# A change to a kernel

A Trainium2 kernel in raw Bass. Each change is traced through the code before it is run; then its result is given, and at the end why.

## The inputs

From the reference program:

~~~python
kernel_name = 'mk_lm_tower_d2_tok_ids1024_r4_1f51e0'
~~~

The reference program's inputs, by name, type and shape:

~~~text
x: int32 [64, 256]
L0_tok_consts: float32 [8]
L0_tok_W: float32 [256, 56]
L0_tok_b: float32 [256]
L0_ffn_w_gate: float32 [768, 256]
L0_ffn_w_up: float32 [768, 256]
L0_ffn_w_down: float32 [256, 768]
L1_attn_Wq: float32 [256, 256]
L1_attn_Wk: float32 [256, 256]
L1_attn_Wv: float32 [256, 256]
L1_attn_Wo: float32 [256, 256]
L1_attn_w_score: float32 [16]
L1_ffn_W_r: float32 [256, 256]
L1_ffn_W_k: float32 [256, 256]
L1_ffn_W_v: float32 [256, 256]
L1_ffn_mu_r: float32 [256]
L1_ffn_mu_k: float32 [256]
~~~

## The kernel

This version passes the check below. Parts that the changes do not touch are left out, as marked.

~~~python
from contextlib import ExitStack
import numpy as np
import concourse.bass as bass
from concourse import mybir
ALU = mybir.AluOpType
ACT = mybir.ActivationFunctionType
AX = mybir.AxisListType
F32 = mybir.dt.float32
F16 = mybir.dt.float16
BF16 = mybir.dt.bfloat16
I32 = mybir.dt.int32
I16 = mybir.dt.int16
U16 = mybir.dt.uint16
RMAX = bass.bass_isa.ReduceOp.max
P = 128
NB, T, D, H = 64, 256, 256, 16
HD = D // H
KT = T // P
NTILE = NB * KT
DH = D // P
FF = 768
FT = FF // P
# ... lines 23 to 26 left out
EPS = 1e-5
# ... lines 28 to 30 left out
class At:
    def __init__(self, off, j=None, trips=0):
        self.off, self.j, self.trips = off, j, trips
    def plus(self, k):
        return At(self.off + k, self.j, self.trips)
    def count(self, per=1, extra=0):
        fixed = per * self.off + extra
        return fixed if self.j is None else self.j * (2 * per) + fixed
    def half(self, per=1, extra=0):
        fixed = per * (self.off // 2) + extra
        return fixed if self.j is None else self.j * per + fixed
# ... lines 42 to 48 left out
def wait(eng, sem, value, most=None):
    if isinstance(value, int):
        if most is not None:
            value = min(value, most)
        if value <= 0:
            return
    eng.wait_ge(sem, value)
def over_batches(eng, body, first, last, counters=()):
# ... lines 57 to 72 left out
class Steps:
    def __init__(self, eng, sem, waited=None):
        self.eng, self.sem, self.waited, self.n, self.j, self.per = eng, sem, waited, 0, None, 0
    def after(self, ins):
# ... lines 77 to 82 stand in the diff
        self.start = self.n
    def batch_ends(self):
# ... lines 85 to 102 left out
def setup_phase(nc, sem, G, ids, consts, w_tok, b_tok, ffn_w, l1_w, mu_r, mu_k, w_score):
    with ExitStack() as own:
        def tmp(name, shape, dt=F32):
            return own.enter_context(nc.sbuf_tensor(name, shape, dt))
# ... lines 107 to 122 left out
        const_ready, dve_step, turned, act_ev, dve_ev = (
# ... lines 124 to 141 left out
        for i, dst in enumerate(G.l1_wT):
            jobs.append(([l1_nat[i][:, o, h * P:(h + 1) * P] for h in range(DH) for o in range(DH)],
                         ("copy", flat(dst[:]))))
        for i, (hi, lo) in enumerate(G.ffn_wT):
            if i < 2:
                src = [ffn_nat[i][:, t * D + h * P:t * D + (h + 1) * P] for h in range(DH) for t in range(FT)]
            else:
                src = [ffn_nat[i][:, o * FF + t * P:o * FF + (t + 1) * P] for t in range(FT) for o in range(DH)]
# ... lines 150 to 153 left out
        with nc.Block() as block:
# ... lines 155 to 235 left out
            def _(dve):
# ... lines 237 to 312 left out
                steps.after(v.tensor_scalar(G.mu_k1[:], G.mu_k[:], -1.0, 1.0, ALU.mult, ALU.add))
def newton_rsqrt(steps, v, y, t, var):
    steps.after(v.tensor_scalar(t.bitcast(I32), var.bitcast(I32), 1, None, ALU.logical_shift_right))
    steps.after(v.tensor_scalar(y.bitcast(I32), t.bitcast(I32), -1.0, float(0x5F3759DF), ALU.mult, ALU.add))
    for _ in range(3):
# ... lines 318 to 337 stand in the diff
            return own.enter_context(nc.sbuf_tensor("a0_" + name, shape, dt))
        feat = tmp("feat", [P, 2, KT * 64])
        featT = tmp("featT", [RAW + 1, KT, P])
        h0 = tmp("h0", [P, 2, KT, D])
        h1 = tmp("h1", [P, 2, KT, D])
        xv = tmp("xv", [P, 2, KT, H, 32])
        qn = tmp("qn", [P, 2, KT, H, 4, HD], F16)
        kn = tmp("kn", [P, 2, KT, H, 4, HD], F16)
        qk = tmp("qk", [P, 2, 4, T], F16)
        e = tmp("e", [P, 4, 2, 384])
        oT = tmp("oT", [P, 2, T])
        an = tmp("an", [P, KT, 8, HD])
# ... lines 350 to 357 stand in the diff
        psO = own.enter_context(nc.psum_tensor("a0ps_values", [P, 2, T], F32))
# ... lines 359 to 367 stand in the diff
            def _(sp):
                def load(at):
                    wait(sp, S["featT_turned"], at.count(1, -1))
                    sp.dma_start(feat[:, at.slot, :], at.of(G.feats)).then_inc(S[f"feat_in{at.slot}"], 16)
                def store(at):
                    wait(sp, S["h1_ready"], at.count(1, 1))
                    sp.dma_start(at.of(G.h1), h1[:, at.slot].rearrange("p k d -> p (k d)")).then_inc(S[f"h1_out{at.slot}"], 16)
# ... lines 375 to 386 stand in the diff
                    sp.wait_ge(S[f"xT_out{i}"], 16 * NB // 2)
            @block.gpsimd
            def _(pool):
                g = nc.gpsimd
# ... lines 391 to 407 stand in the diff
            @block.tensor
# ... lines 409 to 432 stand in the diff
                            for kt in range(KT):
                                hd = 4 * g + 2 * pr
                                ins = turn(psQ[:, g % 2, half + pr, kt * P:(kt + 1) * P],
                                           src[:, at.slot, kt, hd:hd + 2].rearrange("p h q d -> p (h q d)"), G.ident16[:])
                    ins.then_inc(S["qk_turned"], 1)
                def scores(at, g):
                    wait(pe, S["qk_ready"], at.count(G4, g + 1))
                    for pr in range(2):
                        n = 2 * g + pr
                        wait(pe, S["exp_ready"], at.count(PR, n - 1))
# ... lines 443 to 451 left out
                        ins.then_inc(S["scored"], 1)
                def values(at, g):
                    wait(pe, S["exp_ready"], at.count(PR, 2 * g + 2))
                    if g % 2 == 0:
                        wait(pe, S["oT_ready"], at.count(2, g // 2))
                    for part in range(2):
                        for h in range(4):
                            ee = e[:, (2 * g + h // 2) % 4, h % 2, :]
                            out = psO[32 * h:32 * h + 32, g % 2, P * part:T]
                            ins = mm(out, xv[:, at.slot, part, 4 * g + h, :], ee[:, 256 * part:256 + P * part],
                                     start=part == 0 and g % 2 == 0, stop=True, skip_group_check=True)
# ... lines 463 to 473 stand in the diff
                    ins.then_inc(S["back_turned"], 1)
                def x2_turned(at):
                    wait(pe, S["x2_ready"], at.count(1, 1))
                    wait(pe, S["back_used"], at.count(2, 3), 2 * NB)
                    for dh in range(DH):
                        for kt in range(KT):
                            ins = turn(psM[:, dh, kt * P:(kt + 1) * P], x2[:, at.slot, kt, dh * P:(dh + 1) * P], G.ident[:])
                    ins.then_inc(S["xT_turned"], 1)
# ... lines 482 to 515 stand in the diff
            @block.scalar
            def _(act):
                a = nc.scalar
                def feats_copied(at):
                    wait(act, S["featT_turned"], at.count(1, 1))
                    wait(act, S["h0_summed"], at.count(1))
                    a.copy(featT[:], psM[0:RAW + 1, :, 0:P]).then_inc(S["featT_ready"], 1)
                def h0_copied(at):
                    wait(act, S["h0_summed"], at.count(1, 1))
                    wait(act, S["h1_ready"], at.count(1, -1))
                    a.copy(h0[:, at.slot], psM[:]).then_inc(S["h0_ready"], 1)
# ... lines 527 to 537 stand in the diff
                        wait(act, S["scored"], at.count(PR, n + 1))
                        wait(act, S["valued"], at.count(G4, g - 1))
                        a.activation(e[:, n % 4], psS[:, 2 * pr:2 * pr + 2, 0:384], ACT.Exp,
                                     scale=ATT_SCALE).then_inc(S["exp_ready"], 1)
                def xT_copied(at):
                    wait(act, S["xT_turned"], at.count(1, 1))
                    wait(act, S[f"xT_out{at.slot}"], at.half(16))
# ... lines 545 to 589 stand in the diff
                    v.tensor_copy(oT[:], psO[:]).then_inc(S["oT_ready"], 1)
                def added(at, half):
                    wait(dve, S["back_turned"], at.count(2, half + 1))
                    heads = psM[:].rearrange("p k (h d) -> p k h d", d=32)
                    cols = slice(half * P, (half + 1) * P)
                    steps.after(v.reciprocal(rec[:], heads[:, :, :, HD]))
                    v.tensor_tensor(an[:], heads[:, :, :, 0:HD], rec[:].unsqueeze(3).broadcast_to([P, KT, 8, HD]),
                                    ALU.mult).then_inc(S["back_used"], 1)
                    wait(dve, S["back_used"], at.count(2, half + 1))
                    if half == 0:
                        wait(dve, S[f"h1_out{at.slot}"], at.half(16))
                    ins = v.tensor_tensor(h1[:, at.slot, :, cols], an[:].rearrange("p k h d -> p k (h d)"),
                                          h0[:, at.slot, :, cols], ALU.add)
                    if half == 0:
                        steps.after(ins)
# ... lines 605 to 647 stand in the diff
    steps.after(v.tensor_scalar(s, m, 1.0 / 32767.0, 1e-12, ALU.mult, ALU.max))
# ... lines 649 to 657 left out
def gate_phase(nc, sem, G):
    with ExitStack() as own:
        def tmp(name, shape, dt=F32):
            return own.enter_context(nc.sbuf_tensor("g_" + name, shape, dt))
# ... lines 662 to 667 left out
        S = {n: sem("g_" + n) for n in ("x_in0", "x_in1", "xi_ready", "hi_ready", "lo_ready", "summed", "gate_ready",
                                        "amax_step", "xhl_out0", "xhl_out1", "gate_out0", "gate_out1", "dve_step",
                                        "amax_ready", "amax_all")}
        with nc.Block() as block:
            @block.sync
            def _(sp):
                def load(at):
                    wait(sp, S["xi_ready"], at.count(1, -1))
                    sp.dma_start(x[:, at.slot, :], at.of(G.xT)).then_inc(S[f"x_in{at.slot}"], 16)
                def body(at):
                    if at.j is not None or at.off + 2 < NB:
                        load(at.plus(2))
                    wait(sp, S["lo_ready"], at.count(1, 1))
                    sp.dma_start(at.of(G.xhl), xhl[:, at.slot].rearrange("p a b c -> p (a b c)")).then_inc(S[f"xhl_out{at.slot}"], 16)
                    wait(sp, S["gate_ready"], at.count(3, 3))
                    sp.dma_start(at.of(G.gate), gate[:, at.slot]).then_inc(S[f"gate_out{at.slot}"], 16)
# ... lines 684 to 691 left out
                def body(at):
                    wait(pe, S["lo_ready"], at.count(1, 1))
                    wait(pe, S["gate_ready"], at.count(3, -3))
                    banks = ps[:, 4 * at.slot:4 * at.slot + 3].rearrange("p b t q -> p (b t) q")
                    u = at.slot
                    ffn_products(nc.tensor.matmul, banks, *G.ffn_wT[0], xhl[:, u, 0], xhl[:, u, 1]).then_inc(S["summed"], 1)
# ... lines 698 to 718 left out
            def _(dve):
                v = nc.vector
                steps = Steps(dve, S["dve_step"])
# ... lines 722 to 728 left out
                def low(at):
                    wait(dve, S["hi_ready"], at.count(1, 1))
                    wait(dve, S["xi_ready"], at.count(1, 1))
                    wait(dve, S["summed"], at.count(1, -1))
                    wait(dve, S[f"xhl_out{at.slot}"], at.half(16))
                    v.tensor_tensor(xhl[:, at.slot, 1].rearrange("p a b -> p (a b)"), xi[:],
                                    xhl[:, at.slot, 0].rearrange("p a b -> p (a b)"), ALU.subtract).then_inc(S["lo_ready"], 1)
# ... lines 736 to 746 left out
                v.tensor_copy(amax[:, 1:2], amax[:, 0:1]).then_inc(S["amax_ready"], 1)
# ... lines 748 to 752 left out
def silu_phase(nc, sem, G):
    with ExitStack() as own:
        def tmp(name, shape, dt=F32):
            return own.enter_context(nc.sbuf_tensor("s_" + name, shape, dt))
# ... lines 757 to 766 left out
        S = {n: sem("s_" + n) for n in ("x_in0", "x_in1", "gate_in0", "gate_in1", "scale_ready", "summed", "up_used",
                                        "gi_ready", "sig_ready", "sq_ready", "gs_ready", "gs_used", "gs_out0", "gs_out1",
                                        "dve_step", "amax_ready", "amax_all", "amax_fixed")}
        with nc.Block() as block:
            @block.sync
            def _(sp):
                def load(at):
                    wait(sp, S["summed"], at.count(1, -1))
                    sp.dma_start(xhl[:, at.slot].rearrange("p a b c -> p (a b c)"), at.of(G.xhl)).then_inc(S[f"x_in{at.slot}"], 16)
                    wait(sp, S["gi_ready"], at.count(1, -1))
                    sp.dma_start(gate[:, at.slot], at.of(G.gate)).then_inc(S[f"gate_in{at.slot}"], 16)
                def body(at):
                    if at.j is not None or at.off + 2 < NB:
                        load(at.plus(2))
                    wait(sp, S["gs_ready"], at.count(1, 1))
                    sp.dma_start(at.of(G.gs), gs[:, at.slot]).then_inc(S[f"gs_out{at.slot}"], 16)
# ... lines 783 to 789 left out
                def body(at):
                    u = at.slot
                    pe.wait_ge(S[f"x_in{u}"], at.half(16, 16))
                    wait(pe, S["up_used"], at.count(1, -1))
                    banks = ps[:, 4 * u:4 * u + 3].rearrange("p b t q -> p (b t) q")
                    ffn_products(nc.tensor.matmul, banks, *G.ffn_wT[1], xhl[:, u, 0], xhl[:, u, 1]).then_inc(S["summed"], 1)
# ... lines 796 to 812 left out
                steps = Steps(dve, S["dve_step"])
# ... lines 814 to 838 left out
                v.tensor_copy(amax[:, 1, 1:2], amax[:, 1, 0:1]).then_inc(S["amax_ready"], 1)
# ... lines 840 to 846 left out
def prod_phase(nc, sem, G):
    with ExitStack() as own:
        def tmp(name, shape, dt=F32):
            return own.enter_context(nc.sbuf_tensor("p_" + name, shape, dt))
# ... lines 851 to 860 left out
        S = {n: sem("p_" + n) for n in ("x_in0", "x_in1", "gs_in0", "gs_in1", "scale_ready", "summed", "ui_ready",
                                        "gi_ready", "prod_ready", "prod_out0", "prod_out1", "dve_step", "amax_ready",
                                        "amax_all")}
        with nc.Block() as block:
            @block.sync
            def _(sp):
                def load(at):
                    wait(sp, S["summed"], at.count(1, -1))
                    sp.dma_start(xhl[:, at.slot].rearrange("p a b c -> p (a b c)"), at.of(G.xhl)).then_inc(S[f"x_in{at.slot}"], 16)
                    wait(sp, S["gi_ready"], at.count(1, -1))
                    sp.dma_start(gs[:, at.slot], at.of(G.gs)).then_inc(S[f"gs_in{at.slot}"], 16)
                def body(at):
                    if at.j is not None or at.off + 2 < NB:
                        load(at.plus(2))
                    wait(sp, S["prod_ready"], at.count(1, 1))
                    sp.dma_start(at.of(G.prod), prod[:, at.slot]).then_inc(S[f"prod_out{at.slot}"], 16)
# ... lines 877 to 883 left out
                def body(at):
                    u = at.slot
                    pe.wait_ge(S[f"x_in{u}"], at.half(16, 16))
                    wait(pe, S["ui_ready"], at.count(3, -3))
                    banks = ps[:, 4 * u:4 * u + 3].rearrange("p b t q -> p (b t) q")
                    ffn_products(nc.tensor.matmul, banks, *G.ffn_wT[1], xhl[:, u, 0], xhl[:, u, 1]).then_inc(S["summed"], 1)
# ... lines 890 to 893 left out
                def body(at):
                    u = at.slot
                    wait(act, S["summed"], at.count(1, 1))
                    wait(act, S["prod_ready"], at.count(1, -1))
                    for b in range(3):
                        nc.scalar.activation(ui[:, u, b * 512:(b + 1) * 512], ps[:, 4 * u + b].rearrange("p t q -> p (t q)"),
                                             ACT.Copy, scale=unscale[:]).then_inc(S["ui_ready"], 1)
# ... lines 901 to 904 left out
                steps = Steps(dve, S["dve_step"])
# ... lines 906 to 925 left out
                v.tensor_copy(amax[:, 1:2], amax[:, 0:1]).then_inc(S["amax_ready"], 1)
# ... lines 927 to 931 left out
def down_phase(nc, sem, G):
    with ExitStack() as own:
        def tmp(name, shape, dt=F32):
            return own.enter_context(nc.sbuf_tensor("d_" + name, shape, dt))
# ... lines 936 to 939 left out
        h1 = tmp("h1", [P, 2, KT, D])
        h2 = tmp("h2", [P, 2, KT, D])
        x3 = tmp("x3", [P, KT, D])
# ... lines 943 to 945 left out
        rest = tmp("rest", [P, KT, 2 * D])
# ... lines 947 to 954 stand in the diff
        psKV = own.enter_context(nc.psum_tensor("dps_kv", [P, KT, 2 * D], F32))
        psQ = own.enter_context(nc.psum_tensor("dps_q", [P, DH, T], F32))
        psC = own.enter_context(nc.psum_tensor("dps_scores", [P, 512], F32))
        S = {n: sem("d_" + n) for n in (
            "prod_in0", "prod_in1", "h1_in0", "h1_in1", "scale_ready", "oi_ready", "hi_ready", "lo_ready", "summed",
            "h2_ready", "x3_ready", "x3_turned", "xT_ready", "kv_summed", "q_summed", "part0_ready", "rest_ready",
            "part1_ready", "part2_ready", "q_ready", "kw_ready", "sc_ready", "sc_turned", "scT_ready", "h2_out0",
            "h2_out1", "q_out0", "q_out1", "kv_out0", "kv_out1", "sc_out0", "sc_out1", "dve_step", "dve_waited")}
        with nc.Block() as block:
            @block.sync
            def _(sp):
                def load(at):
                    u = at.slot
                    wait(sp, S["oi_ready"], at.count(1, -1))
                    sp.dma_start(prod[:, u], at.of(G.prod)).then_inc(S[f"prod_in{u}"], 16)
                    wait(sp, S["h2_ready"], at.count(1, -1))
                    sp.dma_start(h1[:, u].rearrange("p k d -> p (k d)"), at.of(G.h1)).then_inc(S[f"h1_in{u}"], 16)
# ... lines 972 to 981 left out
                def body(at):
                    if at.j is not None or at.off + 2 < NB:
                        load(at.plus(2))
                    if at.j is not None or at.off > 0:
                        store(at.plus(-1))
# ... lines 987 to 994 left out
            def _(pe):
                mm, turn = nc.tensor.matmul, nc.tensor.transpose
                def down(at):
# ... lines 998 to 1031 left out
                def scores_turned(at):
                    wait(pe, S["sc_ready"], at.count(1, 1))
                    wait(pe, S["scT_ready"], at.count(1))
                    for kt in range(KT):
                        ins = turn(psC[0:H, kt * P:(kt + 1) * P], sc[:, kt, :], G.ident[:])
# ... lines 1037 to 1046 stand in the diff
                x3_turned(At(NB - 1))
                projections(At(NB - 1))
                scores_turned(At(NB - 1))
            @block.scalar
            def _(act):
                a = nc.scalar
                def high(at):
                    wait(act, S["oi_ready"], at.count(1, 1))
                    wait(act, S["summed"], at.count(1, -1))
                    a.copy(ohl[:, at.slot, 0].rearrange("p a b -> p (a b)"), oi[:]).then_inc(S["hi_ready"], 1)
# ... lines 1057 to 1064 left out
                def parts(at):
                    u = at.slot
                    wait(act, S["kv_summed"], at.count(1, 1))
                    wait(act, S[f"kv_out{u}"], at.half(16))
                    a.copy(kv[:, u, :, 0, :], psKV[:]).then_inc(S["part0_ready"], 1)
                    wait(act, S["rest_ready"], at.count(1, 1))
                    a.copy(kv[:, u, :, 1, :], rest[:]).then_inc(S["part1_ready"], 1)
# ... lines 1072 to 1075 left out
                def body(at):
                    has_last = at.j is not None or at.off > 0
# ... lines 1078 to 1092 left out
            def _(dve):
                v = nc.vector
                steps = Steps(dve, S["dve_step"], S["dve_waited"])
# ... lines 1096 to 1105 left out
                def low(at):
                    wait(dve, S["hi_ready"], at.count(1, 1))
                    wait(dve, S["summed"], at.count(1, -1))
                    wait(dve, S["oi_ready"], at.count(1, 1))
                    v.tensor_tensor(ohl[:, at.slot, 1].rearrange("p a b -> p (a b)"), oi[:],
                                    ohl[:, at.slot, 0].rearrange("p a b -> p (a b)"), ALU.subtract).then_inc(S["lo_ready"], 1)
                def residual(at):
                    u = at.slot
                    wait(dve, S["summed"], at.count(1, 1))
                    dve.wait_ge(S[f"h1_in{u}"], at.half(16, 16))
                    wait(dve, S[f"h2_out{u}"], at.half(16))
# ... lines 1117 to 1124 stand in the diff
                    wait(dve, S["part2_ready"], at.count(1))
                    v.tensor_tensor(rest[:], psKV[:], kv[:, at.slot, :, 0, :], ALU.subtract).then_inc(S["rest_ready"], 1)
                    w = G.w_score[:].unsqueeze(1).broadcast_to([P, H, HD])
                    for kt in range(KT):
                        ins = v.tensor_tensor(kw[:, kt].rearrange("p (h d) -> p h d", d=HD),
# ... lines 1130 to 1149 left out
def topk_phase(nc, sem, G):
    R = NB * H // P
    with ExitStack() as own:
        def tmp(name, shape, dt=F32):
            return own.enter_context(nc.sbuf_tensor("t_" + name, shape, dt))
# ... lines 1155 to 1162 left out
        S = {n: sem("t_" + n) for n in ("sc_in", "rank_ready", "turned", "copied", "dve_step")}
        with nc.Block() as block:
# ... lines 1165 to 1169 left out
            def _(dve):
                v = nc.vector
                steps = Steps(dve, S["dve_step"])
                steps.after(v.memset(ones[:], 1.0))
                dve.wait_ge(S["sc_in"], 16)
                for r in range(R):
                    src = sc[:, r, :]
                    for _ in range(TOPK // 8):
                        steps.after(v.max(best[:], src))
                        steps.after(v.match_replace(work[:], best[:], src, -3e38))
                        src = work[:]
# ... lines 1181 to 1200 left out
def attn1_phase(nc, sem, G, out):
    with ExitStack() as own:
        def tmp(name, shape, dt=F32):
            return own.enter_context(nc.sbuf_tensor("b_" + name, shape, dt))
        kv = tmp("kv", [P, 2, KT, 3, 2 * D], BF16)
        qT = tmp("qT", [P, 2, DH, T])
        h2 = tmp("h2", [P, 2, KT, D])
# ... lines 1208 to 1217 left out
        h3 = tmp("h3", [P, 2, KT, D])
        x4 = tmp("x4", [P, KT, D])
# ... lines 1220 to 1222 left out
        th = tmp("th", [P, KT, D])
        kr = tmp("kr", [P, DH, T])
# ... lines 1225 to 1232 stand in the diff
        psO = own.enter_context(nc.psum_tensor("bps_out", [P, 2, T], F32))
        psM = own.enter_context(nc.psum_tensor("bps_misc", [P, 2, T], F32))
        psF = own.enter_context(nc.psum_tensor("bps_ffn", [P, 2, T], F32))
        S = {n: sem("b_" + n) for n in (
# ... lines 1237 to 1240 left out
            "rv_summed", "rv_ready", "res_ready", "out0", "out1", "dve_step", "dve_waited", "init")}
        with nc.Block() as block:
            @block.sync
            def _(sp):
                def load(at):
# ... lines 1246 to 1257 left out
                def body(at):
                    if at.j is not None or at.off + 2 < NB:
                        load(at.plus(2))
                    if at.j is not None or at.off > 0:
                        store(at.plus(-1))
# ... lines 1263 to 1269 left out
            def _(pe):
# ... lines 1271 to 1323 left out
                def values(at, half):
# ... lines 1325 to 1331 left out
                def back(at, half):
# ... lines 1333 to 1379 left out
                def body(at):
                    last, this, nxt = at.plus(-1), at, at.plus(1)
                    if at.j is not None:
                        has_last = has_this = has_next = True
                    else:
                        has_last, has_this, has_next = at.off > 0, at.off < NB, at.off + 1 < NB
# ... lines 1386 to 1429 left out
            def _(act):
                a = nc.scalar
                def kept_values(at):
# ... lines 1433 to 1435 left out
                    src = psV[:, 0:D].rearrange("p (s h d) -> p s h d", s=8, h=2)
# ... lines 1437 to 1447 left out
                def oT_copied(at, half):
                    wait(act, S["valued"], at.count(2, half + 1))
                    wait(act, S["back_turned"], at.count(2, half - 1))
                    a.copy(oT[:, 2 * half:2 * half + 2], psO[:]).then_inc(S["oT_ready"], 1)
# ... lines 1452 to 1473 left out
                def body(at):
                    last, this, nxt = at.plus(-1), at, at.plus(1)
                    if at.j is not None:
                        has_last = has_this = has_next = True
                    else:
                        has_last, has_this, has_next = at.off > 0, at.off < NB, at.off + 1 < NB
# ... lines 1480 to 1506 left out
            def _(dve):
                v = nc.vector
                steps = Steps(dve, S["dve_step"], S["dve_waited"])
# ... lines 1510 to 1527 left out
                def normalised(at, half):
# ... lines 1529 to 1533 left out
                    v.tensor_tensor(an[:, :, hs], heads[:, :, :, 0:HD],
                                    rec[:, :, hs].unsqueeze(3).broadcast_to([P, KT, 8, HD]), ALU.mult).then_inc(S["an_used"], 1)
# ... lines 1536 to 1539 left out
                def residual(at):
                    u = at.slot
                    wait(dve, S["o_summed"], at.count(1, 1))
                    dve.wait_ge(S[f"h2_in{u}"], at.half(16, 16))
# ... lines 1544 to 1551 stand in the diff
                    wait(dve, S["kk_summed"], at.count(1))
                    for i, mu in enumerate((G.mu_r, G.mu_k)):
                        for dh in range(DH):
                            ins = v.scalar_tensor_tensor(xm[:, i, dh], xp[:, dh, 1:T + 1], mu[:, dh:dh + 1], mix[:, i, dh],
                                                         ALU.mult, ALU.add)
# ... lines 1557 to 1569 left out
                def body(at):
                    last, this, nxt = at.plus(-1), at, at.plus(1)
                    if at.j is not None:
                        has_last = has_this = has_next = True
                    else:
                        has_last, has_this, has_next = at.off > 0, at.off < NB, at.off + 1 < NB
# ... lines 1576 to 1607 left out
def tower(nc, x, tok_consts, tok_w, tok_b, w_gate, w_up, w_down, wq, wk, wv, wo, w_score, w_r, w_k, w_v, mu_r, mu_k, out):
    with ExitStack() as ctx:
        def sb(name, shape, dt=F32):
            return ctx.enter_context(nc.sbuf_tensor(name, shape, dt))
        def scratch(name, shape, dt=F32):
# ... lines 1613 to 1632 left out
        G.h1 = scratch("h1_dram", [NB, P, KT * D])
# ... lines 1634 to 1638 left out
        G.h2 = scratch("h2_dram", [NB, P, KT * D])
# ... lines 1640 to 1676 left out
~~~

## The check

Each version is built for the chip and then run in the instruction-level simulator with its race detector on. The run must end, and the outputs must be finite and agree with the reference within bounds. A version can fail by a data race, a semaphore race, a deadlock, NaN or inf, wrong values, a read of memory that it has not written, or a refusal by the build. The simulator fills memory that was never written with NaN and refuses most reads of bytes that still belong to an earlier tile.

## Change 1, to the kernel above

~~~diff
--- before.py
+++ after.py
@@ -77,6 +77,9 @@
         self.n += 1
         ins.then_inc(self.sem, 1)
         self.eng.wait_ge(self.sem, self.n if self.j is None else self.j * (2 * self.per) + self.n)
+    def go(self, ins):
+        self.n += 1
+        ins.then_inc(self.sem, 1)
     def apart(self):
         self.eng.sem_inc(self.waited, 1)
     def batch_begins(self):
@@ -318,20 +321,29 @@
         steps.after(v.tensor_tensor(t, y, y, ALU.mult))
         steps.after(v.scalar_tensor_tensor(t, t, -0.5, var, ALU.mult, ALU.mult))
         steps.after(v.scalar_tensor_tensor(y, t, 1.5, y, ALU.add, ALU.mult))
-def layer_norm(steps, v, src, stats, aggr, var, t, y, outs):
-    for kt in range(KT):
-        steps.after(v.bn_stats(stats[:, kt, :], src[:, kt, :]))
+class Norm:
+    def __init__(self, tmp, many):
+        n = many * KT
+        self.stats, self.aggr, self.var, self.t, self.y = (
+            tmp(name, s) for name, s in (("stats", [P, n, 6]), ("aggr", [P, n, 2]), ("var", [P, n]), ("t", [P, n]), ("y", [P, n])))
+    def moments(self, steps, v, i, src):
+        rows = range(i * KT, (i + 1) * KT)
+        for kt, r in enumerate(rows):
+            (steps.after if kt == KT - 1 else steps.go)(v.bn_stats(self.stats[:, r, :], src[:, kt, :]))
         steps.apart()
-        steps.after(v.bn_aggr(aggr[:, kt, :], stats[:, kt, :]))
-    steps.after(v.tensor_scalar(var[:], aggr[:, :, 1], EPS, None, ALU.add))
-    newton_rsqrt(steps, v, y[:], t[:], var[:])
-    for kt in range(KT):
-        ins = v.tensor_scalar(outs[kt], src[:, kt, :] if len(outs[kt].shape) == 2 else
-                              src[:, kt, :].rearrange("p (h d) -> p h d", d=HD),
-                              aggr[:, kt, 0:1], y[:, kt:kt + 1], ALU.subtract, ALU.mult)
-        if kt < KT - 1:
-            steps.after(ins)
-    return ins
+        for kt, r in enumerate(rows):
+            (steps.after if kt == KT - 1 else steps.go)(v.bn_aggr(self.aggr[:, r, :], self.stats[:, r, :]))
+    def roots(self, steps, v, i0, i1):
+        c = slice(i0 * KT, i1 * KT)
+        steps.after(v.tensor_scalar(self.var[:, c], self.aggr[:, c, 1], EPS, None, ALU.add))
+        newton_rsqrt(steps, v, self.y[:, c], self.t[:, c], self.var[:, c])
+    def apply(self, v, i, src, outs):
+        for kt in range(KT):
+            r = i * KT + kt
+            ins = v.tensor_scalar(outs[kt], src[:, kt, :] if len(outs[kt].shape) == 2 else
+                                  src[:, kt, :].rearrange("p (h d) -> p h d", d=HD),
+                                  self.aggr[:, r, 0:1], self.y[:, r:r + 1], ALU.subtract, ALU.mult)
+        return ins
 def attn0_phase(nc, sem, G):
     with ExitStack() as own:
         def tmp(name, shape, dt=F32):
@@ -350,8 +362,7 @@
         rec = tmp("rec", [P, KT, 8])
         x2 = tmp("x2", [P, 2, KT, D])
         xT = tmp("xT", [P, 2, DH, T])
-        stats, aggr, var, t2, y2 = (tmp(n, s) for n, s in (("stats", [P, KT, 6]), ("aggr", [P, KT, 2]),
-                                                           ("var", [P, KT]), ("t2", [P, KT]), ("y2", [P, KT])))
+        norm = Norm(tmp, 2)
         amax = tmp("amax", [P, 2])
         psS = own.enter_context(nc.psum_tensor("a0ps_scores", [P, 4, 512], F32))
         psQ = own.enter_context(nc.psum_tensor("a0ps_turned", [P, 2, 4, T], F16))
@@ -359,9 +370,9 @@
         psM = own.enter_context(nc.psum_tensor("a0ps_misc", [P, KT, D], F32))
         S = {n: sem("a0_" + n) for n in (
             "feat_in0", "feat_in1", "featT_turned", "featT_ready", "h0_summed", "h0_ready", "xv_ready", "hi_ready",
-            "lo_ready", "kn_ready", "qk_turned", "qk_ready", "scored", "exp_ready", "valued", "oT_ready",
+            "kn_ready", "qk_turned", "qk_ready", "scored", "exp_ready", "valued", "oT_ready",
             "back_turned", "back_used", "h1_ready", "x2_ready", "xT_turned", "xT_ready", "h1_out0", "h1_out1",
-            "xT_out0", "xT_out1", "dve_step", "dve_waited", "pe_waited", "pool_waited", "init", "amax_ready")}
+            "xT_out0", "xT_out1", "dve_step", "dve_waited", "pe_waited", "init", "amax_ready")}
         G4, PR = 4, 8
         with nc.Block() as block:
             @block.sync
@@ -375,12 +386,13 @@
                     wait(sp, S["xT_ready"], at.count(1, 1))
                     sp.dma_start(at.of(G.xT), xT[:, at.slot].rearrange("p k d -> p (k d)")).then_inc(S[f"xT_out{at.slot}"], 16)
                 def body(at):
-                    if at.j is not None or at.off + 1 < NB:
-                        load(at.plus(1))
+                    if at.j is not None or at.off + 3 < NB:
+                        load(at.plus(3))
                     if at.j is not None or at.off > 0:
                         store(at.plus(-1))
-                load(At(0))
-                over_batches(sp, body, 3, 1)
+                for n in range(3):
+                    load(At(n))
+                over_batches(sp, body, 3, 3)
                 store(At(NB - 1))
                 for i in range(2):
                     sp.wait_ge(S[f"h1_out{i}"], 16 * NB // 2)
@@ -391,17 +403,6 @@
                 g.memset(xv[:].rearrange("p s k h d -> p (s k h) d")[:, :, HD:32], 0.0).then_inc(S["init"], 1)
                 pool.wait_ge(S["init"], 1)
                 g.memset(xv[:].rearrange("p s k h d -> p (s k h) d")[:, :, HD:HD + 1], 1.0).then_inc(S["init"], 1)
-                def body(at):
-                    u = at.slot
-                    q = qn[:, u].rearrange("p k h q d -> p (k h) q d")
-                    k = kn[:, u].rearrange("p k h q d -> p (k h) q d")
-                    wait(pool, S["qk_turned"], at.count(G4, -G4))
-                    for part, ready in ((0, S["hi_ready"]), (1, S["lo_ready"])):
-                        wait(pool, ready, at.count(1, 1))
-                        pool.sem_inc(S["pool_waited"], 1)
-                        for i in range(2):
-                            g.tensor_copy(k[:, :, 2 * part + i], q[:, :, part]).then_inc(S["kn_ready"], 1)
-                over_batches(pool, body, 3, 1)
                 pool.wait_ge(S["amax_ready"], 1)
                 g.partition_all_reduce(G.scale_x[:, 0:1], amax[:, 0:1], P, RMAX).then_inc(S["init"], 1)
                 pool.wait_ge(S["init"], 3)
@@ -409,24 +410,23 @@
             def _(pe):
                 mm, turn = nc.tensor.matmul, nc.tensor.transpose
                 def feats_turned(at):
-                    pe.wait_ge(S[f"feat_in{at.slot}"], at.half(16, 16))
                     wait(pe, S["xT_ready"], at.count(1, -2))
-                    wait(pe, S["featT_ready"], at.count(1))
-                    wait(pe, S["h0_ready"], at.count(1))
-                    wait(pe, S["back_used"], at.count(2, -3))
+                    if at.j is None:
+                        wait(pe, S["h0_ready"], at.count(1))
+                        wait(pe, S["back_used"], at.count(2, -3))
                     pe.sem_inc(S["pe_waited"], 1)
                     for kt in range(KT):
                         ins = turn(psM[0:RAW + 1, kt, 0:P], feat[:, at.slot, kt * 64:kt * 64 + RAW + 1], G.ident[:])
                     ins.then_inc(S["featT_turned"], 1)
                 def tokens(at):
                     wait(pe, S["featT_ready"], at.count(1, 1))
+                    wait(pe, S["back_used"], at.count(2, -2))
                     for kt in range(KT):
                         ins = mm(psM[:, kt, :], featT[:, kt, :], G.tok_wT[:], start=True, stop=True)
                     ins.then_inc(S["h0_summed"], 1)
                 def turned(at, g):
                     if g == 0:
-                        wait(pe, S["kn_ready"], at.count(4, 4))
-                        wait(pe, S["lo_ready"], at.count(1, 1))
+                        wait(pe, S["kn_ready"], at.count(1, 1))
                     wait(pe, S["qk_ready"], at.count(G4, g - 1))
                     for half, src in ((0, qn), (2, kn)):
                         for pr in range(2):
@@ -463,11 +463,14 @@
                     ins.then_inc(S["valued"], 1)
                 def back(at, half):
                     wait(pe, S["oT_ready"], at.count(2, half + 1))
-                    wait(pe, S["featT_ready"], at.count(1, 3 if half else 2), NB)
                     if half == 0:
                         wait(pe, S["h0_ready"], at.count(1, 2), NB)
+                        if at.j is None:
+                            wait(pe, S["back_used"], at.count(2))
                     else:
-                        wait(pe, S["xT_ready"], at.count(1))
+                        wait(pe, S["featT_ready"], at.count(1, 3), NB)
+                        if at.j is None:
+                            wait(pe, S["xT_ready"], at.count(1))
                     for gg in range(2):
                         for kt in range(KT):
                             ins = turn(psM[:, kt, gg * P:(gg + 1) * P], oT[:, gg, kt * P:(kt + 1) * P], G.ident[:])
@@ -482,34 +485,34 @@
                 def body(at):
                     has_next = at.j is not None or at.off + 1 < NB
                     has_last = at.j is not None or at.off > 0
+                    if has_last:
+                        values(at.plus(-1), 3)
                     turned(at, 1)
                     scores(at, 0)
                     if has_last:
-                        values(at.plus(-1), 3)
-                    if has_next:
-                        feats_turned(at.plus(1))
+                        back(at.plus(-1), 1)
                     turned(at, 2)
                     scores(at, 1)
+                    if has_next:
+                        tokens(at.plus(1))
                     values(at, 0)
-                    if has_last:
-                        back(at.plus(-1), 1)
-                    if has_next:
-                        wait(pe, S["back_used"], at.count(2))
-                        tokens(at.plus(1))
                     turned(at, 3)
                     scores(at, 2)
                     values(at, 1)
                     scores(at, 3)
                     values(at, 2)
+                    back(at, 0)
                     if has_next:
                         turned(at.plus(1), 0)
-                    back(at, 0)
                     if has_last:
                         x2_turned(at.plus(-1))
+                    if at.j is not None or at.off + 2 < NB:
+                        feats_turned(at.plus(2))
                 feats_turned(At(0))
                 tokens(At(0))
+                feats_turned(At(1))
                 turned(At(0), 0)
-                over_batches(pe, body, 3, 1)
+                over_batches(pe, body, 4, 2)
                 values(At(NB - 1), 3)
                 back(At(NB - 1), 1)
                 x2_turned(At(NB - 1))
@@ -527,11 +530,13 @@
                 def high(at):
                     wait(act, S["xv_ready"], at.count(1, 1))
                     wait(act, S["qk_turned"], at.count(G4, -G4))
-                    wait(act, S["kn_ready"], at.count(4, -4))
                     src = xv[:, at.slot].rearrange("p k h d -> p (k h) d")[:, :, 0:HD]
-                    dst = qn[:, at.slot].rearrange("p k h q d -> p (k h) q d")
-                    a.copy(dst[:, :, 0], src)
-                    a.copy(dst[:, :, 2], src).then_inc(S["hi_ready"], 1)
+                    dst = qn[:, at.slot].rearrange("p k h (i q) d -> p (k h) i q d", q=2)
+                    a.copy(dst[:, :, :, 0], src.unsqueeze(2).broadcast_to([P, KT * H, 2, HD])).then_inc(S["hi_ready"], 1)
+                def qk_copied(at, g):
+                    wait(act, S["qk_turned"], at.count(G4, g + 1))
+                    wait(act, S["scored"], at.count(PR, 2 * g - 2))
+                    a.copy(qk[:, g % 2], psQ[:, g % 2]).then_inc(S["qk_ready"], 1)
                 def exps(at, g):
                     for pr in range(2):
                         n = 2 * g + pr
@@ -545,45 +550,48 @@
                     a.copy(xT[:, at.slot], psM[:]).then_inc(S["xT_ready"], 1)
                 def body(at):
                     has_next = at.j is not None or at.off + 1 < NB
+                    qk_copied(at, 1)
                     exps(at, 0)
-                    if has_next:
-                        feats_copied(at.plus(1))
+                    qk_copied(at, 2)
                     exps(at, 1)
                     if has_next:
                         h0_copied(at.plus(1))
+                    qk_copied(at, 3)
                     exps(at, 2)
                     if has_next:
                         high(at.plus(1))
                     exps(at, 3)
+                    if has_next:
+                        qk_copied(at.plus(1), 0)
                     if at.j is not None or at.off > 0:
                         xT_copied(at.plus(-1))
+                    if at.j is not None or at.off + 2 < NB:
+                        feats_copied(at.plus(2))
                 feats_copied(At(0))
                 h0_copied(At(0))
+                feats_copied(At(1))
                 high(At(0))
-                over_batches(act, body, 3, 1)
+                qk_copied(At(0), 0)
+                over_batches(act, body, 4, 2)
                 xT_copied(At(NB - 1))
             @block.vector
             def _(dve):
                 v = nc.vector
                 steps = Steps(dve, S["dve_step"], S["dve_waited"])
                 def norm0(at):
-                    wait(dve, S["h0_ready"], at.count(1, 1))
                     wait(dve, S["valued"], at.count(G4, -G4))
-                    wait(dve, S["lo_ready"], at.count(1))
-                    layer_norm(steps, v, h0[:, at.slot], stats, aggr, var, t2, y2,
-                               [xv[:, at.slot, kt, :, 0:HD] for kt in range(KT)]).then_inc(S["xv_ready"], 1)
-                def low(at):
+                    wait(dve, S["kn_ready"], at.count(1))
+                    norm.apply(v, 1, h0[:, at.slot], [xv[:, at.slot, kt, :, 0:HD] for kt in range(KT)]).then_inc(S["xv_ready"], 1)
+                def parts(at):
                     wait(dve, S["hi_ready"], at.count(1, 1))
                     wait(dve, S["qk_turned"], at.count(G4, -G4))
-                    wait(dve, S["kn_ready"], at.count(4, -4))
-                    dst = qn[:, at.slot].rearrange("p k h q d -> p (k h) q d")
+                    q = qn[:, at.slot].rearrange("p k h q d -> p (k h) q d")
+                    k = kn[:, at.slot].rearrange("p k h q d -> p (k h) q d")
                     src = xv[:, at.slot].rearrange("p k h d -> p (k h) d")[:, :, 0:HD]
-                    steps.after(v.tensor_tensor(dst[:, :, 1], src, dst[:, :, 0], ALU.subtract))
-                    v.tensor_tensor(dst[:, :, 3], src, dst[:, :, 0], ALU.subtract).then_inc(S["lo_ready"], 1)
-                def qk_copied(at, g):
-                    wait(dve, S["qk_turned"], at.count(G4, g + 1))
-                    wait(dve, S["scored"], at.count(PR, 2 * g - 2))
-                    v.tensor_copy(qk[:, g % 2], psQ[:, g % 2]).then_inc(S["qk_ready"], 1)
+                    steps.go(v.tensor_tensor(q[:, :, 1], src, q[:, :, 0], ALU.subtract))
+                    steps.after(v.tensor_copy(k[:, :, 0:2], q[:, :, 0].unsqueeze(2).broadcast_to([P, KT * H, 2, HD])))
+                    v.tensor_copy(q[:, :, 3], q[:, :, 1])
+                    v.tensor_copy(k[:, :, 2:4], q[:, :, 1].unsqueeze(2).broadcast_to([P, KT * H, 2, HD])).then_inc(S["kn_ready"], 1)
                 def oT_copied(at, half):
                     wait(dve, S["valued"], at.count(G4, 2 * half + 2))
                     wait(dve, S["back_turned"], at.count(2, half))
@@ -605,43 +613,49 @@
                     else:
                         ins.then_inc(S["h1_ready"], 1)
                 def norm1(at):
-                    wait(dve, S["h1_ready"], at.count(1, 1))
                     wait(dve, S["xT_turned"], at.count(1, -1))
-                    layer_norm(steps, v, h1[:, at.slot], stats, aggr, var, t2, y2,
-                               [x2[:, at.slot, kt, :] for kt in range(KT)]).then_inc(S["x2_ready"], 1)
+                    norm.apply(v, 0, h1[:, at.slot], [x2[:, at.slot, kt, :] for kt in range(KT)]).then_inc(S["x2_ready"], 1)
+                def x2_largest(at):
                     wait(dve, S["x2_ready"], at.count(1, 1))
                     steps.after(v.tensor_reduce(amax[:, 1:2], x2[:, at.slot].rearrange("p k d -> p (k d)"), AX.X,
                                                 ALU.max, apply_absolute_value=True))
                     steps.after(v.tensor_tensor(amax[:, 0:1], amax[:, 0:1], amax[:, 1:2], ALU.max))
                 def body(at):
+                    last, this, nxt = at.plus(-1), at, at.plus(1)
+                    has_this = at.j is not None or at.off < NB
                     has_next = at.j is not None or at.off + 1 < NB
                     has_last = at.j is not None or at.off > 0
-                    qk_copied(at, 1)
-                    if has_last:
-                        oT_copied(at.plus(-1), 1)
-                    qk_copied(at, 2)
-                    if has_last:
-                        added(at.plus(-1), 1)
+                    if has_last:
+                        oT_copied(last, 1)
+                        added(last, 1)
+                        wait(dve, S["h1_ready"], last.count(1, 1))
+                        norm.moments(steps, v, 0, h1[:, last.slot])
                     if has_next:
-                        norm0(at.plus(1))
-                    qk_copied(at, 3)
+                        wait(dve, S["h0_ready"], nxt.count(1, 1))
+                        norm.moments(steps, v, 1, h0[:, nxt.slot])
+                    if has_last or has_next:
+                        norm.roots(steps, v, 0 if has_last else 1, 2 if has_next else 1)
                     if has_next:
-                        low(at.plus(1))
-                    oT_copied(at, 0)
-                    if has_last:
-                        norm1(at.plus(-1))
+                        norm0(nxt)
+                    if has_last:
+                        norm1(last)
                     if has_next:
-                        qk_copied(at.plus(1), 0)
-                    added(at, 0)
+                        parts(nxt)
+                    if has_this:
+                        oT_copied(this, 0)
+                    if has_last:
+                        x2_largest(last)
+                    if has_this:
+                        added(this, 0)
                 steps.after(v.memset(amax[:], 0.0))
                 dve.wait_ge(S["init"], 2)
+                dve.wait_ge(S["h0_ready"], 1)
+                norm.moments(steps, v, 1, h0[:, 0])
+                norm.roots(steps, v, 1, 2)
                 norm0(At(0))
-                low(At(0))
-                qk_copied(At(0), 0)
+                parts(At(0))
                 over_batches(dve, body, 3, 1, [steps])
-                oT_copied(At(NB - 1), 1)
-                added(At(NB - 1), 1)
-                norm1(At(NB - 1))
+                body(At(NB))
                 v.tensor_copy(amax[:, 1:2], amax[:, 0:1]).then_inc(S["amax_ready"], 1)
 def quant_scale(steps, v, scale, i):
     m, s, r = (scale[:, 3 * i + k:3 * i + k + 1] for k in range(3))
@@ -947,8 +961,7 @@
         kw = tmp("kw", [P, KT, D])
         sc = tmp("sc", [P, KT, H])
         scT = tmp("scT", [H, 2, T])
-        stats, aggr, var, t2, y2 = (tmp(n, s) for n, s in (("stats", [P, KT, 6]), ("aggr", [P, KT, 2]),
-                                                           ("var", [P, KT]), ("t2", [P, KT]), ("y2", [P, KT])))
+        norm = Norm(tmp, 1)
         unscale = tmp("unscale", [P, 2])
         psD = own.enter_context(nc.psum_tensor("dps_down", [P, 2, KT, D], F32))
         psT = own.enter_context(nc.psum_tensor("dps_turned", [P, DH, T], F32))
@@ -1037,10 +1050,9 @@
                     ins.then_inc(S["sc_turned"], 1)
                 def body(at):
                     has_last = at.j is not None or at.off > 0
+                    down(at)
                     if has_last:
                         x3_turned(at.plus(-1))
-                    down(at)
-                    if has_last:
                         projections(at.plus(-1))
                         scores_turned(at.plus(-1))
                 over_batches(pe, body, 3, 1)
@@ -1117,8 +1129,9 @@
                     v.scalar_tensor_tensor(h2[:, u], psD[:, u], unscale[:, 1:2], h1[:, u], ALU.mult, ALU.add).then_inc(S["h2_ready"], 1)
                     wait(dve, S["h2_ready"], at.count(1, 1))
                     wait(dve, S["x3_turned"], at.count(1))
-                    layer_norm(steps, v, h2[:, u], stats, aggr, var, t2, y2,
-                               [x3[:, kt, :] for kt in range(KT)]).then_inc(S["x3_ready"], 1)
+                    norm.moments(steps, v, 0, h2[:, u])
+                    norm.roots(steps, v, 0, 1)
+                    norm.apply(v, 0, h2[:, u], [x3[:, kt, :] for kt in range(KT)]).then_inc(S["x3_ready"], 1)
                     wait(dve, S["x3_ready"], at.count(1, 1))
                 def key_scores(at):
                     wait(dve, S["part0_ready"], at.count(1, 1))
@@ -1225,8 +1238,7 @@
         ka = tmp("ka", [P, DH, T])
         rv = tmp("rv", [P, KT, D])
         res = tmp("res", [P, 2, KT, D])
-        stats, aggr, var, t2, y2 = (tmp(n, s) for n, s in (("stats", [P, KT, 6]), ("aggr", [P, KT, 2]),
-                                                           ("var", [P, KT]), ("t2", [P, KT]), ("y2", [P, KT])))
+        norm = Norm(tmp, 1)
         psA = own.enter_context(nc.psum_tensor("bps_gather", [P, 2, 512], F32))
         psV = own.enter_context(nc.psum_tensor("bps_values", [P, 512], F32))
         psE = own.enter_context(nc.psum_tensor("bps_scores", [P, 2, 512], F32))
@@ -1544,8 +1556,9 @@
                     v.tensor_tensor(h3[:, u], psM[:], h2[:, u], ALU.add).then_inc(S["h3_ready"], 1)
                     wait(dve, S["h3_ready"], at.count(1, 1))
                     wait(dve, S["x4_turned"], at.count(1))
-                    layer_norm(steps, v, h3[:, u], stats, aggr, var, t2, y2,
-                               [x4[:, kt, :] for kt in range(KT)]).then_inc(S["x4_ready"], 1)
+                    norm.moments(steps, v, 0, h3[:, u])
+                    norm.roots(steps, v, 0, 1)
+                    norm.apply(v, 0, h3[:, u], [x4[:, kt, :] for kt in range(KT)]).then_inc(S["x4_ready"], 1)
                     wait(dve, S["x4_ready"], at.count(1, 1))
                 def mixes(at):
                     wait(dve, S["mix_ready"], at.count(1, 1))
~~~

### Trace

1. Hunks in order.
 - `Steps.go`: increments `dve_step` without a wait.
 - `Norm` replaces `layer_norm`: buffers stats, aggr, var, t, y, sized `many*KT`.
 - attn0 buffers become `Norm(tmp, 2)`; `S` loses `lo_ready` and `pool_waited`.
 - sync: loads run three batches ahead into the two `feat` slots.
 - gpsimd: the `kn` copies are removed.
 - PE: `feats_turned`, `tokens`, `turned`, `back` and `body` change waits and order on `psM`.
 - ACT: `high` rewritten, `qk_copied` moved here, body reordered.
 - DVE: `parts`, split norms, `x2_largest`, new body order.
 - down and attn1: `Norm(tmp, 1)`; the PE order in down changes.

2. `Steps.go` and `moments`. For KT=2, `bn_stats` row 0 uses `go` and row 1 uses `after`, which waits on the total n. The value n is reached only when both increments have landed, so `bn_aggr` of either row reads finished stats. The second pair is the same: `roots` begins after both `bn_aggr`. Closed by `self.eng.wait_ge(self.sem, ... self.n)`.

3. `Norm` indices. With many=2 the rows are 0..3. `moments(...,1,...)` writes rows 2,3; `roots(1,2)` covers columns 2:4; `apply(v,1)` reads r=2,3. In a middle trip `roots(0,2)` covers columns 0:4, with both moments written before it. At the last call `body(At(64))`, has_next is false, so `roots(0,1)` covers only 0:2. `newton_rsqrt` calls `.bitcast(I32)` on slices where it earlier received `t[:]`, which are also access patterns. Nothing is read before its write.

4. sync loads. `load(At(0))` and `load(At(1))` wait for nothing (count -1 and 0). `load(At(2))` waits `featT_turned >= 1`, which frees slot 0. In the body at n, `load(n+3)` waits `featT_turned >= n+2`, meaning batch n+1, the former tenant of that slot, has been turned. The overwrite direction is ordered.

5. The opposite direction: who waits for the loaded bytes? The load ends in `.then_inc(S[f"feat_in{at.slot}"], 16)`. The diff deletes `pe.wait_ge(S[f"feat_in{at.slot}"], at.half(16, 16))` from `feats_turned`. Is it re-added elsewhere? The waits left in `feats_turned` are `xT_ready` count(1,-2), and for static trips `h0_ready` count(1) and `back_used` count(2,-3). `feats_copied` waits `featT_turned` and `h0_summed`. `tokens` waits `featT_ready` and `back_used`. The PE prologue is `feats_turned(At(0))` directly. No printed wait in the phase names `feat_in0` or `feat_in1`.

6. Run by hand for batch 0: `xT_ready` value -2 returns early in `wait`; `h0_ready` value 0 returns early; `back_used` value -3 returns early. Then `pe.sem_inc(S["pe_waited"], 1)` runs, and `turn(psM[0:RAW + 1, kt, 0:P], feat[:, 0, ...])` reads `feat` slot 0. The SP queue issues the DMA into the same bytes with no edge to the PE. The Trainium skill's DMA page says data is known to have landed only when the full increment of 16 has arrived, and puts the fixed cost near 2 µs. The PE therefore reads while the write is open.

7. Does a later batch get the order indirectly? `feats_turned(At(1))` follows `tokens(At(0))`, whose waits come from PE and ACT work, never from SP. In the middle trip n=10, `feats_turned(12)` waits `xT_ready >= 10`. SP's `load(12)` was issued in its body 9, and no consumer waits on `feat_in0`. `sp` does wait on PE (`featT_turned`), but that edge points the other way. The `h1_out` and `xT_out` waits concern stores with their own semaphores, and those waits that reach PE here are for stores that SP issued before `load(12)`. Every batch is unordered, batch 0 most plainly.

8. Remaining PE and `psM` order. `feats_turned(n+2)` in the loop waits `xT_ready >= n`, which is `xT_copied(n-1)`, the reader of the preceding `x2_turned(n-1)`. `back(n-1,1)` waits `featT_ready >= n+2`, the copy of batch n+1. `tokens(n+1)` waits `back_used >= 2n`, that is `added(n-1,1)`. `back(n,0)` waits `h0_ready >= n+2`. `x2_turned(n-1)` waits `back_used >= 2n+1`, which is `added(n,0)`. The `psM` chain holds.

9. `parts` takes over from gpsimd. `xv`, `q[:, :, 0]` and `q[:, :, 2]` are ready by `hi_ready`. The residual write uses `go`, and the `after` on the following copy waits for both, so `q[:, :, 1]` is complete before it is copied. `q[:, :, 3]` carries no increment of its own. VectorE is a strict FIFO per the Trainium skill and the later `k[:, :, 2:4]` copy carries `kn_ready`; PE reads after `kn_ready`. `norm0` waits `kn_ready`, so `xv` is no longer being read. These operands are in SBUF and legal.

10. Deadlock probe for body n. DVE needs `h0_ready` n+2; ACT's `h0_copied(n+1)` needs `h0_summed` n+2 and `h1_ready >= n`, which DVE supplies earlier by `added(n-1,1)`. PE's `tokens(n+1)` comes before `values(n,0)`. `turned(n+1,0)` needs `kn_ready` n+2, which ACT's `high` and DVE's `parts` provide before `added(this, 0)`. No cycle appears in the printed lines. `qk_copied` on ACT reads `psQ` under `qk_turned` and writes under `scored`, as it did on DVE.

11. Down and attn1 call `moments`, `roots`, `apply` in the old order. PE runs `down(at)` ahead of `x3_turned(at-1)`; the body of `down` is left out, so its slots cannot be checked here.

12. Weighing: the fault in steps 5 to 7 is certain on every schedule and is met at the first PE instruction reading `feat`. Its form is an unordered DMA write and PE read of the same SBUF bytes. A NaN or never-written complaint is the rival form, since the first read may precede the first landing, but the missing order itself is what the race detector looks for. The forecast is a data race on `feat`.

Verdict before the run: it fails with a data race (chance of passing: 3 in 100).

### Result

The version failed with a data race.

~~~text
RaceCondition: Single-core race (core 0)
READ(a0_feat) without proper synchronization with prior op WRITE(a0_feat) that updates a0_feat_in0 to 16, but this READ only waited on a0_feat_in0 >= 0 since its last clear or decrement (16 increments before that are not counted). The prior op is SDMA packets on HWDGE queue of SP (qSPDynamicHW) engines 0,1,2,3,4,5,6,7,8,9,10,11,12,13,14,15 (#18 on engine 0).
Prior Instruction I-433 :  SP DMACopy out=[dt.float32@a0_feat_set:[[256, 128], [1, 128]]] in=[dt.float32@feats_dram_set:[[128, 128], [1, 128]]] queue=qSPDynamicHW mode=Copy oob_is_err=True cce_op=AluOpType.bypass single_packet=False ant_dge_precooked=True  update:S[a0_feat_in0]+=16
Current Instruction I-531 :  PE Matmult out=[dt.float32@a0ps_misc_set:[[512, 57], [1, 128]]] in=[dt.float32@ident_set:[[128, 128], [1, 128]], dt.float32@a0_feat_set:[[256, 128], [1, 57]]] start_tensor_calc=True stop_tensor_calc=True is_transpose=True tile_size=(128, 64) tile_position=(0, 0) 
~~~

## Trying a fix

Steps 5 to 7 found this. I-433 is the `feat` load that raises `a0_feat_in0` to 16; I-531 is the PE turn, which "only waited on a0_feat_in0 >= 0". The deleted `pe.wait_ge` must return in `feats_turned`, the only printed reader of `feat`.

~~~diff
--- before.py
+++ after.py
@@ -411,4 +411,5 @@
                 mm, turn = nc.tensor.matmul, nc.tensor.transpose
                 def feats_turned(at):
+                    pe.wait_ge(S[f"feat_in{at.slot}"], at.half(16, 16))
                     wait(pe, S["xT_ready"], at.count(1, -2))
                     if at.j is None:
~~~

The count `at.half(16, 16)` covers every load of a slot up to the batch at hand. The next load of that slot waits for `featT_turned`, so its increments come after this wait. Load n+2 is issued in SP body n-1 and needs only the turn of batch n, so no cycle appears. The remaining risk is a second fault that the first one hid, perhaps in the left-out `down` or in the reordered `psM` chain. Chance of passing: 85 in 100.

The patched version passed the check.

The run confirms that the restored wait cures the fault in the simulator; the patched version was not run on a chip. It adds no further order and keeps the rest of the change, whose hunks no run tested alone. "must return in `feats_turned`" is too strict: PE waits before each of its calls would serve. "needs only the turn of batch n" omits SP's program order: from n = 3 on, `store(n-3)` and its waits precede load n+2. "Load n+2 is issued in SP body n-1" holds from n = 1 on; load 2 is issued before SP's first body.

## Why change 1 failed

The deciding rule is the Trainium skill's DMA rule: only the full increment of 16 shows that the data has landed. Before the change, `pe.wait_ge(S[f"feat_in{at.slot}"], at.half(16, 16))` protected the read: 16 for a slot's first batch and 16 more for each later use. The missing order would matter on a chip too: the transpose could read `feat` before the load's bytes have arrived (not run).

The trace in hindsight. The trace's forecast was right. Step 5 decided it, by finding that the `feat_in` wait had gone and that no printed wait replaced it. The conclusion of steps 6 and 7 holds as well: neither batch 0 nor a later batch gets the order indirectly.

Step 9 is incomplete on `xv`: `kn_ready` covers its readers in `high` and `parts`, but PE's `values` also reads it, and `norm0`'s wait on `valued` covers that.

The result settles step 12's doubt between a race and a never-written complaint: the check reported the race. The patched version keeps everything else, so in the simulator the `psM` order of step 8, the `parts` copies of step 9 and the absence of a cycle in step 10 held. Step 11 left `down` open because its body is left out; the patched version settles that for the simulator only.

To carry over. When a change rewrites the waits of a function that consumes a DMA load, list each load's completion semaphore and find a wait on its full count before the first read; waits on other engines' progress do not by themselves show that the data has landed.
